# A change to a kernel

A Trainium2 kernel in raw Bass. Each change is traced through the code before it is run; then its result is given, and at the end why.

## The inputs

From the reference program:

~~~python
kernel_name = 'mk_gnn_preln_d1_gnn_r32_0dda8d'
_drawn_inputs = setup_inputs
def setup_inputs(seed: int=0):
    np.random.seed(seed)
    _w = jnp.asarray
    def _rec_inputs():
        import jax
        import jax.numpy as jnp
        _gk = jax.random.key(seed)
        x = -0.0001006 + 1 * jax.random.normal(jax.random.fold_in(_gk, 1), (3125, 96), jnp.float32)
        _s = jax.random.randint(jax.random.fold_in(_gk, 2), (50000,), 0, 3125, jnp.int32)
        _d = jax.random.randint(jax.random.fold_in(_gk, 3), (50000,), 0, 3125, jnp.int32)
        _loop = jnp.arange(3125, dtype=jnp.int32)
        src = jnp.concatenate([_s, _d, _loop])
        dst = jnp.concatenate([_d, _s, _loop])
        _o = jnp.argsort(dst, stable=True)
        src = src[_o]
        dst = dst[_o]
        edge_attr_17 = jax.random.uniform(jax.random.fold_in(_gk, 11), (103125, 17), jnp.float32, 0.0, 1)
        return (x, src, dst, edge_attr_17)
    x, src, dst, edge_attr_17 = _rec_inputs()
    def _L0_gnn_setup():
        import jax, jax.numpy as jnp
        import numpy as np
        N = 50000
        E = 25000
        D = 96
        ED = 17
        key = jax.random.key(seed)
        ks = jax.random.split(key, 12)
        x = jax.random.normal(ks[0], (N, D), dtype=jnp.float32)
        edge_index = jax.random.randint(ks[1], (2, E), 0, N, dtype=jnp.int64)
        edge_attr = jax.random.uniform(ks[2], (E, ED), dtype=jnp.float32)
        s = 1.0 / np.sqrt(ED)
        W1 = jax.random.uniform(ks[3], (D, ED), jnp.float32, -s, s)
        b1 = jax.random.uniform(ks[4], (D,), jnp.float32, -s, s)
        s = 1.0 / np.sqrt(D)
        W2 = jax.random.uniform(ks[5], (D, D), jnp.float32, -s, s)
        b2 = jax.random.uniform(ks[6], (D,), jnp.float32, -s, s)
        Ws = jax.random.uniform(ks[7], (D, D), jnp.float32, -s, s)
        bs = jax.random.uniform(ks[8], (D,), jnp.float32, -s, s)
        Wn = jax.random.uniform(ks[9], (D, D), jnp.float32, -s, s)
        bn = jax.random.uniform(ks[10], (D,), jnp.float32, -s, s)
        return {'x': x, 'edge_index': edge_index, 'edge_attr': edge_attr, 'W1': W1, 'b1': b1, 'W2': W2, 'b2': b2, 'Ws': Ws, 'bs': bs, 'Wn': Wn, 'bn': bn}
    _L0_gnn_all = _L0_gnn_setup()
    _L0_gnn_in = {k: v for k, v in _L0_gnn_all.items() if k in ('W1', 'b1', 'W2', 'b2', 'Ws', 'bs', 'Wn', 'bn')}
    del _L0_gnn_all
    return {'x': x, 'src': src, 'dst': dst, 'edge_attr_17': edge_attr_17, 'L0_gnn_W1': _L0_gnn_in['W1'], 'L0_gnn_b1': _L0_gnn_in['b1'], 'L0_gnn_W2': _L0_gnn_in['W2'], 'L0_gnn_b2': _L0_gnn_in['b2'], 'L0_gnn_Ws': _L0_gnn_in['Ws'], 'L0_gnn_bs': _L0_gnn_in['bs'], 'L0_gnn_Wn': _L0_gnn_in['Wn'], 'L0_gnn_bn': _L0_gnn_in['bn']}
def setup_inputs(seed=0):
    import zlib
    import numpy as np
    out = dict(_drawn_inputs(seed))
    spreads = {}
    factors = {}
    for name, (base, spread) in spreads.items():
        noise = np.random.default_rng([zlib.crc32(name.encode()), seed]).standard_normal(out[name].shape)
        drawn = base * np.exp(spread * noise) if base else spread * noise
        out[name] = jnp.asarray(drawn.astype(out[name].dtype))
    for name, factor in factors.items():
        out[name] = (out[name] * factor).astype(out[name].dtype)
    return out
~~~

## The kernel

This version passes the check below.

~~~python
import concourse.bass as bass
from concourse import mybir
from contextlib import ExitStack
N, D, ED, E = 3125, 96, 17, 103125
P = 128
TILE = P
BLOCK = 4
HALF = 4
HTILES = BLOCK * HALF
UNIT = 2 * HALF
TILES = -(-E // TILE)
BLOCKS = -(-TILES // BLOCK)
UNITS = BLOCKS // UNIT
REST = BLOCKS - UNITS * UNIT
HALVES = -(-BLOCKS // HALF)
TPAD = HALVES * HTILES
PADS = TPAD * TILE - E
BPAD = HALVES * HALF
PEG = (2, 2)
UPEG = sum(PEG)
PMAX = max(PEG)
WIN = 32
SWEEP = 512
SWEEPS = -(-N // SWEEP)
AGGW = SWEEPS * SWEEP
NP = 125
NC = N // NP
NQ = NC // 5
CHUNKS = [(0, 9), (9, 17), (17, NC)]
NPARTS = 3
A_PART = [0, 0, 0, 1, 1, 1, 2]
W_PART = [0, 1, 2, 0, 1, 2, 0]
KA = len(A_PART) * ED
KS = KA + NPARTS
assert AGGW >= N + WIN and KS <= P and 0 < REST <= HALF and TILES - UNITS * UNIT * BLOCK <= HTILES - PMAX
PICKS = PMAX * TILE
PICKS_LATE = 3
def peg_before(u, k):
    return UPEG * u + (0 if k else -PEG[0])
def peg_slices(k):
    work = [(j, c) for j in range(PEG[k]) for c in range(NC)]
    return [work[q * len(work) // HALF:(q + 1) * len(work) // HALF] for q in range(HALF)]
def peg_ends(k, q):
    return [j for j, c in peg_slices(k)[q] if c == NC - 1]
def peg_bank(k, j):
    return (j + k * PEG[0]) % 2
def peg_reuse(k, j):
    order = [peg_bank(a, b) for a in range(2) for b in range(PEG[a])] * 2
    at = UPEG + j + k * PEG[0]
    return next(d for d in range(1, at) if order[at - d] == order[at])
def gnn_layer(nc, x, src, src_rows, dst, attr, attr_rows, w1, w1_part, b1, w2, ws, wn, out):
    fp32, bf16, fp16, i32 = (mybir.dt.float32, mybir.dt.bfloat16, mybir.dt.float16, mybir.dt.int32)
    ALU = mybir.AluOpType
    ACT = mybir.ActivationFunctionType
    AX = mybir.AxisListType
    x_v = x.rearrange("(p c) f -> p c f", p=NP)
    out_v = out.rearrange("(p c) f -> p c f", p=NP)
    h_dram = nc.dram_tensor("h_rows", [N, D], fp32, kind="Internal").ap()
    h_v = h_dram.rearrange("(p c) f -> p c f", p=NP)
    with ExitStack() as ctx:
        def sb(name, shape, dt=fp32):
            return ctx.enter_context(nc.sbuf_tensor(name, shape, dt))
        def sem(name):
            return ctx.enter_context(nc.semaphore(name))
        def bank(name, dt=fp32):
            return ctx.enter_context(nc.psum_tensor(name, [P, 2048 // mybir.dt.size(dt)], dt))
        w1_sb = sb("w1_sb", [KS, D])
        w1_pick = sb("w1_pick", [KS, NPARTS])
        w1_hi = sb("w1_hi", [KS, D], bf16)
        w1_mid = sb("w1_mid", [KS, D], bf16)
        w1_r = sb("w1_r", [KS, D])
        w1_s = sb("w1_s", [KS, D], bf16)
        b1_sb = sb("b1_sb", [D, 1])
        w2_sb = sb("w2_sb", [D + 1, D])
        ws_sb = sb("ws_sb", [D + 2, D])
        wn_sb = sb("wn_sb", [D, D])
        x_sb = sb("x_sb", [NP, NC, D])
        h_sb = sb("h_sb", [NP, NC, D])
        tmp_n = sb("tmp_n", [NP, NC, D])
        stats = sb("stats", [NP, NC, 6])
        stat = sb("stat", [NP, 6, NC])
        h_part = sb("h_part", [NP, NPARTS, NC, D], bf16)
        hT = sb("hT", [D + 2, NC, NP])
        aggT = sb("aggT", [D, AGGW])
        dst_sb = sb("dst_sb", [P, TPAD], i32)
        dstf = sb("dstf", [P, TPAD])
        local = sb("local", [P, TPAD])
        off = sb("off", [P, TPAD])
        base_b = sb("base_b", [P, BPAD])
        base_i = sb("base_i", [1, BPAD], i32)
        outside = sb("outside", [P, 2])
        misfits = sb("misfits", [1, 1], i32)
        iota_i = sb("iota_i", [P, SWEEP], i32)
        iota_f = sb("iota_f", [P, SWEEP])
        diff = sb("diff", [P, P], i32)
        first_i = sb("first_i", [P, 1], i32)
        first = sb("first", [P, 1])
        ident = sb("ident", [P, P])
        ident_b = sb("ident_b", [P, P], bf16)
        ones = sb("ones", [P, P])
        eps = sb("eps", [P, 1])
        idx_sb = [sb(f"idx{k}", [P, HTILES], i32) for k in range(2)]
        srcb = [sb(f"srcb{k}", [NP, PICKS], i32) for k in range(2)]
        srcx = [sb(f"srcx{k}", [NP, PICKS], fp16) for k in range(2)]
        pick = [sb(f"pick{k}", [NP, NC, PICKS], bf16) for k in range(2)]
        nat = [sb(f"nat{k}", [P, HTILES, ED]) for k in range(2)]
        nat_r = sb("nat_r", [P, HTILES, ED])
        stack = [sb(f"stack{k}", [P, HTILES, KS], bf16) for k in range(2)]
        g_sb = [sb(f"gathered{k}", [P, HTILES, D]) for k in range(2)]
        stackT = [sb(f"stackT{k}", [KS, BLOCK * TILE], bf16) for k in range(2)]
        r_sb = [sb(f"relu{k}", [D + 1, BLOCK * TILE]) for k in range(2)]
        msg = [sb(f"msg{k}", [P, BLOCK, D]) for k in range(2)]
        hot = [sb(f"hot{k}", [P, BLOCK, WIN]) for k in range(2)]
        idx_one = sb("idx_one", [P, 1], i32)
        dst_one = sb("dst_one", [P, 1])
        nat_one = sb("nat_one", [P, ED])
        natT_one = sb("natT_one", [ED, TILE])
        hot_sweep = sb("hot_sweep", [P, SWEEP])
        ps_t = bank("ps_t", bf16)
        ps_l1 = [bank(f"ps_l1{k}") for k in range(2)]
        ps_l2 = [bank(f"ps_l2{k}") for k in range(2)]
        ps_ag = bank("ps_ag")
        ps_g = [bank(f"ps_g{k}") for k in range(2)]
        x_in = [sem(f"x_in{q}") for q in range(len(CHUNKS))]
        w_in, dst_in, h_out, stored = (sem(n) for n in ("w_in", "dst_in", "h_out", "stored"))
        v_step, a_step = sem("v_step"), sem("a_step")
        ones_set, iota_set, agg_zero, const_rows, idents = (
            sem(n) for n in ("ones_set", "iota_set", "agg_zero", "const_rows", "idents"))
        var_done, std_done, h_ready, hhi_done, hr_done, hmid_done, h_parts = (
            sem(n) for n in ("var_done", "std_done", "h_ready", "hhi_done", "hr_done", "hmid_done", "h_parts"))
        whi_done, wr_done, wmid_done, w1_ready = (sem(n) for n in ("whi_done", "wr_done", "wmid_done", "w1_ready"))
        base_read, own_rows = sem("base_read"), sem("own_rows")
        dstf_ready, base_ps, outside_ready, count_ps, flag_ready = (
            sem(n) for n in ("dstf_ready", "base_ps", "outside_ready", "count_ps", "flag_ready"))
        node_ps, node_sb = sem("node_ps"), sem("node_sb")
        idx_in = [sem(f"idx_in{k}") for k in range(2)]
        srcb_in = [sem(f"srcb_in{k}") for k in range(2)]
        nat_in = [sem(f"nat_in{k}") for k in range(2)]
        srcx_done, pick_done, ahi_done, ar_done, amid_done, stack_done = (
            sem(n) for n in ("srcx_done", "pick_done", "ahi_done", "ar_done", "amid_done", "stack_done"))
        gathered = [sem(f"gathered_in{s}") for s in range(UNIT)]
        t_done, copy_done, l1_done, relu_done, l2_done, msg_done = (
            sem(n) for n in ("t_done", "copy_done", "l1_done", "relu_done", "l2_done", "msg_done"))
        hot_done, scat_done, agg_done = (sem(n) for n in ("hot_done", "scat_done", "agg_done"))
        peg_done, evac_done = sem("peg_done"), sem("evac_done")
        out_ps, out_ready = sem("out_ps"), sem("out_ready")
        m_nat, m_idx, m_gather, m_t, m_copy, m_l1, m_relu, m_l2, m_msg, m_hot, m_scat, m_agg, m_dst, m_mask = (
            sem("m_" + n) for n in ("nat", "idx", "gather", "t", "copy", "l1", "relu", "l2", "msg", "hot", "scat",
                                    "agg", "dst", "mask"))
        block = ctx.enter_context(nc.Block())
        def known(i):
            return isinstance(i, int)
        def wait_count(eng, s, count):
            if not (known(count) and count < 1):
                eng.wait_ge(s, count)
        def landed(u, s):
            if known(u) and u < 0:
                return 0
            k, q = s // HALF, s % HALF
            each = max(0, min(BLOCK, HTILES - PEG[k] - q * BLOCK))
            first = BLOCK if k == 0 else each
            if known(u) and u == UNITS:
                each_last = max(0, min(BLOCK, TILES - (UNITS * UNIT + s) * BLOCK))
                return 16 * (first + each * (UNITS - 1) + each_last)
            return 16 * first + 16 * each * u
        def flag_on(eng):
            eng.wait_ge(flag_ready, 1)
            return eng.value_load(misfits[0:1, 0:1], min_val=0, max_val=TPAD * TILE)
        NODE_TASKS = -(-NC // 4)
        assert NODE_TASKS <= 2 * HALF
        ps_out = [ps_g[0], ps_g[1], ps_l1[0], ps_l1[1], ps_l2[0]]
        assert len(ps_out) == NQ
        @block.sync
        def _(sp):
            for q, (c0, c1) in enumerate(CHUNKS):
                sp.dma_start(x_sb[0:112, c0:c1], x_v[0:112, c0:c1]).then_inc(x_in[q], 16)
                sp.dma_start(x_sb[112:NP, c0:c1], x_v[112:NP, c0:c1]).then_inc(x_in[q], 16)
            def load_half(u, k):
                h = 2 * u + k
                wait_count(sp, ar_done, h - 1)
                sp.dma_start(nat[k][:, :, :], attr[h]).then_inc(nat_in[k], 16)
                wait_count(sp, srcx_done, h - 1)
                if not (known(u) and h == 0):
                    sp.dma_start(srcb[k][:, :], src_rows[bass.ds(h * HTILES + HTILES - PMAX, PMAX), :].rearrange("t e -> (t e)")
                             .unsqueeze(0).broadcast_to([NP, PICKS])).then_inc(srcb_in[k], 16)
                for q in range(HALF):
                    wait_count(sp, gathered[HALF * k + q], landed(u - 1, HALF * k + q))
                    sp.nop(nofuse=True)
                sp.dma_start(idx_sb[k][:, :], src[h]).then_inc(idx_in[k], 16)
            load_half(0, 0)
            load_half(0, 1)
            for q, (c0, c1) in enumerate(CHUNKS):
                sp.wait_ge(h_ready, q + 1)
                sp.dma_start(h_v[0:112, c0:c1], h_sb[0:112, c0:c1]).then_inc(h_out, 16)
                sp.dma_start(h_v[112:NP, c0:c1], h_sb[112:NP, c0:c1]).then_inc(h_out, 16)
            with sp.Fori(1, UNITS) as u:
                load_half(u, 0)
                load_half(u, 1)
            load_half(UNITS, 0)
            with sp.If(flag_on(sp) > 0):
                def load_tile(t):
                    wait_count(sp, m_gather, 16 * t)
                    sp.dma_start(idx_one[:, :], src_rows[bass.ds(t, 1), :].rearrange("t p -> p t")
                                 ).then_inc(m_idx, 16)
                    wait_count(sp, m_t, t)
                    sp.dma_start(nat_one[:, :], attr_rows[bass.ds(t * TILE, TILE), :]).then_inc(m_nat, 16)
                load_tile(0)
                with sp.Fori(1, TILES) as t:
                    load_tile(t)
            for q in range(NQ):
                sp.wait_ge(out_ready, q + 1)
                sp.dma_start(out_v[:, 5 * q:5 * q + 5], h_sb[:, 5 * q:5 * q + 5]).then_inc(stored, 16)
            sp.wait_ge(stored, 16 * NQ)
        @block.gpsimd
        def _(pool):
            pool.memset(ones[:, :], 1.0).then_inc(ones_set, 1)
            pool.iota(diff[:, :], [[1, P]], base=0, channel_multiplier=-1).then_inc(iota_set, 1)
            pool.iota(first_i[:, :], [[1, 1]], base=0, channel_multiplier=NC).then_inc(iota_set, 1)
            pool.iota(iota_i[:, :], [[1, SWEEP]], base=0, channel_multiplier=0).then_inc(iota_set, 1)
            pool.memset(aggT[:, :], 0.0).then_inc(agg_zero, 1)
            def gather(u, k, tiles):
                pool.wait_ge(idx_in[k], 16 * u + 16)
                wait_count(pool, msg_done, HALF * (2 * u + k - 1))
                pool.nop(nofuse=True)
                for j in range(tiles):
                    pool.indirect_dma_start(
                        g_sb[k][:, j, :], None, h_dram[:, :],
                        bass.IndirectOffsetOnAxis(ap=idx_sb[k][:, j:j + 1], axis=0)
                    ).then_inc(gathered[HALF * k + j // BLOCK], 16)
            pool.wait_ge(h_out, 32 * len(CHUNKS))
            gather(0, 0, HTILES)
            gather(0, 1, HTILES - PEG[1])
            with pool.Fori(1, UNITS) as u:
                gather(u, 0, HTILES - PEG[0])
                gather(u, 1, HTILES - PEG[1])
            gather(UNITS, 0, TILES - UNITS * UNIT * BLOCK)
            with pool.If(flag_on(pool) > 0):
                pool.wait_ge(msg_done, BLOCKS)
                def gather_tile(t):
                    wait_count(pool, m_msg, t)
                    pool.wait_ge(m_idx, 16 * t + 16)
                    pool.nop(nofuse=True)
                    pool.indirect_dma_start(
                        g_sb[0][:, 0, :], None, h_dram[:, :],
                        bass.IndirectOffsetOnAxis(ap=idx_one[:, :], axis=0)).then_inc(m_gather, 16)
                gather_tile(0)
                with pool.Fori(1, TILES) as t:
                    gather_tile(t)
        @block.scalar
        def _(act):
            a = nc.scalar
            act.dma_start(dst_sb[:, :], dst).then_inc(dst_in, 16)
            for t, w in ((w1_sb, w1), (w1_pick, w1_part), (b1_sb, b1), (w2_sb, w2), (ws_sb, ws), (wn_sb, wn)):
                act.dma_start(t[:, :], w).then_inc(w_in, 16)
            act.wait_ge(w_in, 96)
            a.copy(w1_hi[:, :], w1_sb[:, :]).then_inc(whi_done, 1)
            act.wait_ge(var_done, 1)
            a.activation(stat[:, 5, :], stat[:, 4, :], ACT.Sqrt, bias=eps[0:NP, 0:1],
                         scale=1.0 / D).then_inc(std_done, 1)
            act.wait_ge(wr_done, 1)
            a.copy(w1_mid[:, :], w1_r[:, :]).then_inc(wmid_done, 1)
            def attr_hi(u, k):
                act.wait_ge(nat_in[k], 16 * u + 16)
                wait_count(act, t_done, HALF * (2 * u + k - 1))
                a.copy(stack[k][:, :, 0:3 * ED].rearrange("p t (n f) -> p t n f", n=3),
                       nat[k][:, :, :].unsqueeze(2).broadcast_to([P, HTILES, 3, ED])).then_inc(ahi_done, 1)
            def attr_mid(u, k):
                act.wait_ge(ar_done, 2 * u + k + 1)
                a.copy(stack[k][:, :, 3 * ED:6 * ED].rearrange("p t (n f) -> p t n f", n=3),
                       nat_r[:, :, :].unsqueeze(2).broadcast_to([P, HTILES, 3, ED])).then_inc(amid_done, 1)
            def copy_stack(u, s):
                b = UNIT * u + s
                act.wait_ge(t_done, b + 1)
                wait_count(act, l1_done, b - 1)
                a.copy(stackT[s % 2][:, :], ps_t[0:KS, 0:BLOCK * TILE]).then_inc(copy_done, 1)
            def relu(u, s):
                b = UNIT * u + s
                act.wait_ge(l1_done, b + 1)
                wait_count(act, l2_done, b - 1)
                a.activation(r_sb[s % 2][0:D, :], ps_l1[s % 2][0:D, :], ACT.Relu).then_inc(relu_done, 1)
            def evacuate(u, k, j):
                act.wait_ge(peg_done, peg_before(u, k) + j + 1)
                wait_count(act, msg_done, HALF * (2 * u + k - 1))
                a.copy(g_sb[k][:, HTILES - PEG[k] + j, :], ps_g[peg_bank(k, j)][:, 0:D]).then_inc(evac_done, 1)
            def node_evacuate(i):
                act.wait_ge(node_ps, i + 1)
                n = min(4, NC - 4 * i)
                a.copy(hT[0:D, 4 * i:4 * i + n, :],
                       ps_g[i % 2][0:D, 0:n * NP].rearrange("p (c n) -> p c n", c=n)).then_inc(node_sb, 1)
            def turn(u, s, last=False):
                k, q = s // HALF, s % HALF
                eu, ek, eq = (u, k, q - 1) if q else (u, 0, HALF - 1) if k else (u - 1, 1, HALF - 1)
                if not (known(eu) and (eu < 0 or 2 * eu + ek == 0)) and not (last and q):
                    for j in peg_ends(ek, eq):
                        evacuate(eu, ek, j)
                if not last or s + 1 < REST:
                    copy_stack(*((u, s + 1) if s + 1 < UNIT else (u + 1, 0)))
                early = known(u) and u == 0 and s < HALF
                if early:
                    node_evacuate(2 * s)
                relu(u, s)
                if q == 0 and not last:
                    attr_hi(*((u + 1, 0) if k else (u, 1)))
                if q == 1 and not last:
                    attr_mid(*((u + 1, 0) if k else (u, 1)))
                if early and 2 * s + 1 < NODE_TASKS:
                    node_evacuate(2 * s + 1)
            attr_hi(0, 0)
            attr_mid(0, 0)
            copy_stack(0, 0)
            for s in range(UNIT):
                if s == 1:
                    a.copy(h_part[:, 0], h_sb[:, :, :]).then_inc(hhi_done, 1)
                if s == 3:
                    act.wait_ge(hr_done, 1)
                    a.copy(h_part[:, 1], tmp_n[:, :, :]).then_inc(hmid_done, 1)
                turn(0, s)
            with act.Fori(1, UNITS) as u:
                for s in range(UNIT):
                    turn(u, s)
            for s in range(REST):
                turn(UNITS, s, last=True)
            with act.If(flag_on(act) > 0):
                def tile_step(t):
                    act.wait_ge(m_t, t + 1)
                    wait_count(act, m_l1, t)
                    a.copy(natT_one[:, :], ps_l1[1][0:ED, 0:TILE]).then_inc(m_copy, 1)
                    act.wait_ge(m_l1, t + 1)
                    wait_count(act, m_l2, t)
                    a.activation(r_sb[0][0:D, 0:TILE], ps_l1[0][0:D, 0:TILE], ACT.Relu,
                                 bias=b1_sb[:, 0:1]).then_inc(m_relu, 1)
                tile_step(0)
                with act.Fori(1, TILES) as t:
                    tile_step(t)
        @block.tensor
        def _(pe):
            mm = nc.tensor.matmul
            pe.wait_ge(ones_set, 1)
            pe.wait_ge(dstf_ready, 1)
            mm(ps_l2[0][:, 0:BPAD], ones[0:1, :], dstf[0:1, 0:TPAD:BLOCK], start=True, stop=True).then_inc(base_ps, 1)
            pe.wait_ge(const_rows, 4)
            pe.wait_ge(idents, 2)
            pe.wait_ge(w_in, 96)
            pe.wait_ge(base_read, 1)
            pe.wait_ge(w1_ready, 1)
            def node_task(i):
                wait_count(pe, node_sb, i - 1)
                for c in range(min(4, NC - 4 * i)):
                    last = nc.tensor.transpose(ps_g[i % 2][0:D, c * NP:(c + 1) * NP], h_sb[:, 4 * i + c, :],
                                               ident[0:NP, 0:NP])
                last.then_inc(node_ps, 1)
            def own(q):
                for c in range(5):
                    mm(ps_out[q][0:NP, c * D:(c + 1) * D], hT[:, 5 * q + c, :], ws_sb[:, :],
                       start=(c == 0), stop=False)
            def transpose(u, s):
                b = UNIT * u + s
                if s % HALF == 0:
                    pe.wait_ge(stack_done, 2 * u + s // HALF + 1)
                wait_count(pe, copy_done, b)
                for j in range(BLOCK):
                    last = nc.tensor.transpose(ps_t[0:KS, j * TILE:(j + 1) * TILE],
                                               stack[s // HALF][:, (s % HALF) * BLOCK + j, :], ident_b[:, :])
                last.then_inc(t_done, 1)
            def layer1(u, s):
                b = UNIT * u + s
                pe.wait_ge(copy_done, b + 1)
                wait_count(pe, relu_done, b - 1)
                mm(ps_l1[s % 2][0:D, :], w1_s[:, :], stackT[s % 2][:, :], start=True, stop=True).then_inc(l1_done, 1)
            def layer2(u, s):
                b = UNIT * u + s
                pe.wait_ge(relu_done, b + 1)
                wait_count(pe, msg_done, b - 1)
                for j in range(BLOCK):
                    last = mm(ps_l2[s % 2][:, j * D:(j + 1) * D], r_sb[s % 2][:, j * TILE:(j + 1) * TILE],
                              w2_sb[:, :], start=True, stop=True)
                last.then_inc(l2_done, 1)
            def scatter(u, s):
                b = UNIT * u + s
                pe.wait_ge(msg_done, b + 1)
                pe.wait_ge(hot_done, b + 1)
                wait_count(pe, agg_done, b)
                for j in range(BLOCK):
                    last = mm(ps_ag[0:D, 0:WIN], msg[s % 2][:, j, :], hot[s % 2][:, j, :],
                              start=(j == 0), stop=(j == BLOCK - 1))
                last.then_inc(scat_done, 1)
            def gather(u, s):
                k, q = s // HALF, s % HALF
                if q == 0:
                    pe.wait_ge(pick_done, 2 * u + k + 1)
                for j, c in peg_slices(k)[q]:
                    ps = ps_g[peg_bank(k, j)]
                    if c == 0:
                        wait_count(pe, evac_done, peg_before(u, k) + j - peg_reuse(k, j) + 1)
                    at = PMAX - PEG[k] + j
                    for n in range(NPARTS):
                        last = mm(ps[:, 0:D], pick[k][:, c, at * TILE:(at + 1) * TILE], h_part[:, n, c, :],
                                  start=(c == 0 and n == 0), stop=(c == NC - 1 and n == NPARTS - 1))
                    if c == NC - 1:
                        last.then_inc(peg_done, 1)
            def turn(u, s, last=False):
                if not last or s + 1 < REST:
                    transpose(*((u, s + 1) if s + 1 < UNIT else (u + 1, 0)))
                early = known(u) and u == 0 and s < HALF
                if early:
                    node_task(2 * s)
                layer1(u, s)
                if not (known(u) and UNIT * u + s < 1):
                    layer2(*((u, s - 1) if s >= 1 else (u - 1, s + UNIT - 1)))
                if not (known(u) and UNIT * u + s < 2):
                    scatter(*((u, s - 2) if s >= 2 else (u - 1, s + UNIT - 2)))
                if early:
                    if 2 * s + 1 < NODE_TASKS:
                        node_task(2 * s + 1)
                elif not last:
                    gather(u, s)
            transpose(0, 0)
            for s in range(UNIT):
                if s == 0:
                    pe.wait_ge(h_ready, len(CHUNKS))
                if s == HALF:
                    pe.wait_ge(h_parts, 1)
                    pe.wait_ge(node_sb, NODE_TASKS)
                    pe.wait_ge(outside_ready, 1)
                    for k in range(2):
                        last = mm(ps_g[1][0:1, 0:1], outside[:, k:k + 1], ones[:, 0:1], start=(k == 0), stop=(k == 1))
                    last.then_inc(count_ps, 1)
                if s == HALF + 1:
                    pe.wait_ge(flag_ready, 1)
                turn(0, s)
            with pe.Fori(1, UNITS) as u:
                for s in range(UNIT):
                    turn(u, s)
            pe.wait_ge(own_rows, 1)
            for s in range(REST):
                turn(UNITS, s, last=True)
                if s == 0:
                    pe.wait_ge(evac_done, peg_before(UNITS, 0))
                    own(0)
                    own(1)
            layer2(UNITS, REST - 1)
            scatter(UNITS, REST - 2)
            pe.wait_ge(relu_done, BLOCKS)
            own(2)
            own(3)
            pe.wait_ge(msg_done, BLOCKS - 1)
            own(4)
            scatter(UNITS, REST - 1)
            with pe.If(flag_on(pe) > 0):
                pe.wait_ge(agg_done, BLOCKS)
                def tile_step(t):
                    pe.wait_ge(m_nat, 16 * t + 16)
                    wait_count(pe, m_copy, t)
                    nc.tensor.transpose(ps_l1[1][0:ED, 0:TILE], nat_one[:, :], ident[:, :]).then_inc(m_t, 1)
                    pe.wait_ge(m_copy, t + 1)
                    wait_count(pe, m_relu, t)
                    mm(ps_l1[0][0:D, 0:TILE], w1_sb[0:ED, :], natT_one[:, :], start=True, stop=True).then_inc(m_l1, 1)
                    pe.wait_ge(m_relu, t + 1)
                    wait_count(pe, m_msg, t)
                    mm(ps_l2[0][:, 0:D], r_sb[0][:, 0:TILE], w2_sb[:, :], start=True, stop=True).then_inc(m_l2, 1)
                    pe.wait_ge(m_msg, t + 1)
                    for w in range(SWEEPS):
                        pe.wait_ge(m_hot, SWEEPS * t + w + 1)
                        wait_count(pe, m_agg, SWEEPS * t + w)
                        mm(ps_ag[0:D, :], msg[0][:, 0, :], hot_sweep[:, :], start=True, stop=True).then_inc(m_scat, 1)
                tile_step(0)
                with pe.Fori(1, TILES) as t:
                    tile_step(t)
                pe.wait_ge(m_agg, SWEEPS * TILES)
                for q in range(2, NQ):
                    own(q)
            pe.wait_ge(agg_done, BLOCKS)
            for q in range(NQ):
                for c in range(5):
                    last = mm(ps_out[q][0:NP, c * D:(c + 1) * D], aggT[:, 5 * q + c:N:NC], wn_sb[:, :],
                              start=False, stop=(c == 4))
                last.then_inc(out_ps, 1)
        @block.vector
        def _(dve):
            v = nc.vector
            steps = [0]
            def step(ins):
                steps[0] += 1
                ins.then_inc(v_step, 1)
                dve.wait_ge(v_step, steps[0])
            v.memset(eps[:, :], 1e-5)
            for k in range(2):
                v.memset(r_sb[k][D:D + 1, :], 1.0).then_inc(const_rows, 1)
                v.memset(stack[k][:, :, KA:KS], 1.0).then_inc(const_rows, 1)
            for q, (c0, c1) in enumerate(CHUNKS):
                dve.wait_ge(x_in[q], 32)
                for c in range(c0, c1):
                    last = v.bn_stats(stats[:, c, :], x_sb[:, c, :])
            step(last)
            mean_e, mean_o = stats[:, :, 1], stats[:, :, 4]
            v.tensor_tensor(stat[:, 0, :], mean_e, mean_o, ALU.add)
            step(v.tensor_tensor(stat[:, 1, :], mean_e, mean_o, ALU.subtract))
            v.tensor_tensor(stat[:, 2, :], stats[:, :, 2], stats[:, :, 5], ALU.add)
            step(v.tensor_tensor(stat[:, 3, :], stat[:, 1, :], stat[:, 1, :], ALU.mult))
            v.scalar_tensor_tensor(stat[:, 4, :], stat[:, 3, :], D / 4.0, stat[:, 2, :], ALU.mult,
                                   ALU.add).then_inc(var_done, 1)
            v.tensor_scalar(stat[:, 1, :], stat[:, 0, :], 0.5, None, ALU.mult)
            dve.wait_ge(std_done, 1)
            step(v.reciprocal(stat[:, 3, :], stat[:, 5, :]))
            for c0, c1 in CHUNKS:
                for c in range(c0, c1):
                    last = v.tensor_scalar(tmp_n[:, c, :], x_sb[:, c, :], stat[:, 1, c:c + 1], stat[:, 3, c:c + 1],
                                           ALU.subtract, ALU.mult)
                step(last)
                v.tensor_scalar(h_sb[:, c0:c1, :], tmp_n[:, c0:c1, :], 0.0, None, ALU.max).then_inc(h_ready, 1)
            dve.wait_ge(iota_set, 3)
            v.tensor_scalar(ident[:, :], diff[:, :], 0.0, None, ALU.is_equal).then_inc(idents, 1)
            v.tensor_scalar(ident_b[:, :], diff[:, :], 0.0, None, ALU.is_equal).then_inc(idents, 1)
            v.tensor_copy(first[:, :], first_i[:, :]).then_inc(srcx_done, 1)
            v.tensor_copy(iota_f[:, :], iota_i[:, :]).then_inc(pick_done, 1)
            dve.wait_ge(dst_in, 16)
            v.tensor_copy(dstf[:, :], dst_sb[:, :]).then_inc(dstf_ready, 1)
            dve.wait_ge(base_ps, 1)
            v.tensor_scalar(base_b[:, :], ps_l2[0][:, 0:BPAD], 0.0, None, ALU.max).then_inc(base_read, 1)
            dve.wait_ge(base_read, 1)
            step(v.tensor_copy(base_i[:, :], base_b[0:1, :]))
            step(v.tensor_tensor(local[:, :].rearrange("p (g j) -> p g j", j=BLOCK),
                                 dstf[:, :].rearrange("p (g j) -> p g j", j=BLOCK),
                                 base_b[:, :].unsqueeze(2).broadcast_to([P, BPAD, BLOCK]), ALU.subtract))
            dve.wait_ge(whi_done, 1)
            v.tensor_tensor(w1_r[:, :], w1_sb[:, :], w1_hi[:, :], ALU.subtract).then_inc(wr_done, 1)
            def attr_r(u, k):
                h = 2 * u + k
                dve.wait_ge(ahi_done, h + 1)
                wait_count(dve, amid_done, h)
                v.tensor_tensor(nat_r[:, :, :], nat[k][:, :, :], stack[k][:, :, 0:ED],
                                ALU.subtract).then_inc(ar_done, 1)
            def attr_lo(u, k):
                h = 2 * u + k
                dve.wait_ge(amid_done, h + 1)
                v.tensor_tensor(stack[k][:, :, 6 * ED:7 * ED], nat_r[:, :, :], stack[k][:, :, 3 * ED:4 * ED],
                                ALU.subtract).then_inc(stack_done, 1)
            def src_offsets(u, k):
                h = 2 * u + k
                dve.wait_ge(srcb_in[k], 16 * (u + k))
                wait_count(dve, pick_done, h - 1)
                v.tensor_scalar(srcx[k][:, :], srcb[k][:, :], first[0:NP, 0:1], None,
                                ALU.subtract).then_inc(srcx_done, 1)
                dve.wait_ge(srcx_done, h + 1)
            def picks(u, k, q, part):
                h = 2 * u + k
                if q == 0 and part == 0:
                    wait_count(dve, peg_done, peg_before(u - 1, k) + PEG[k])
                cols = slice((PMAX - PEG[k]) * TILE, PICKS)
                c0, c1 = NC * q // HALF, NC * (q + 1) // HALF
                mid = c1 - PICKS_LATE
                for c in range(mid, c1) if part else range(c0, mid):
                    last = v.tensor_scalar(pick[k][:, c, cols], srcx[k][:, cols], float(c), None, ALU.is_equal)
                if q == HALF - 1 and part:
                    last.then_inc(pick_done, 1)
            def message(u, s):
                b, k, q = UNIT * u + s, s // HALF, s % HALF
                dve.wait_ge(l2_done, b + 1)
                dve.wait_ge(gathered[s], landed(u, s))
                if q == HALF - 1:
                    wait_count(dve, evac_done, peg_before(u, k) + PEG[k])
                wait_count(dve, scat_done, b - 1)
                v.tensor_tensor(msg[s % 2][:, :, :],
                                ps_l2[s % 2][:, 0:BLOCK * D].rearrange("p (j f) -> p j f", j=BLOCK),
                                g_sb[k][:, q * BLOCK:(q + 1) * BLOCK, :], ALU.mult).then_inc(msg_done, 1)
            def one_hot(u, s):
                b = UNIT * u + s
                wait_count(dve, scat_done, b - 1)
                v.tensor_tensor(hot[s % 2][:, :, :],
                                local[:, bass.ds(b * BLOCK, BLOCK)].unsqueeze(2).broadcast_to([P, BLOCK, WIN]),
                                iota_f[:, 0:WIN].unsqueeze(1).broadcast_to([P, BLOCK, WIN]),
                                ALU.is_equal).then_inc(hot_done, 1)
            def window(u, s):
                return dve.value_load(base_i[0:1, bass.ds(UNIT * u + s, 1)], min_val=0, max_val=N - 1)
            def aggregate(u, s, at):
                b = UNIT * u + s
                dve.wait_ge(scat_done, b + 1)
                wait_count(dve, agg_done, b)
                win = aggT[:, bass.ds(at, WIN)]
                v.tensor_tensor(win, win, ps_ag[0:D, 0:WIN], ALU.add).then_inc(agg_done, 1)
            def turn(u, s, last=False):
                q = s % HALF
                nu, nk = (u, 1) if s < HALF else (u + 1, 0)
                pu, ps = (u, s - 1) if s else (u - 1, UNIT - 1)
                qu, qs = (u, s - 2) if s >= 2 else (u - 1, s + UNIT - 2)
                adds = not (known(u) and UNIT * u + s < 2)
                before = not (known(u) and UNIT * u + s == 0)
                more = not last and not (known(u) and u == UNITS)
                if before:
                    message(pu, ps)
                if q == 0 and more:
                    src_offsets(nu, nk)
                if q == 1 and more:
                    attr_r(nu, nk)
                if q == 2 and more:
                    attr_lo(nu, nk)
                if before:
                    one_hot(pu, ps)
                if more:
                    picks(nu, nk, q, 0)
                if adds:
                    at = window(qu, qs)
                if more:
                    picks(nu, nk, q, 1)
                if adds:
                    aggregate(qu, qs, at)
            attr_r(0, 0)
            dve.wait_ge(wmid_done, 1)
            step(v.tensor_tensor(w1_r[:, :], w1_r[:, :], w1_mid[:, :], ALU.subtract))
            step(v.tensor_scalar(w1_r[:, :], w1_r[:, :], w1_pick[:, 2:3], None, ALU.mult))
            step(v.scalar_tensor_tensor(w1_r[:, :], w1_mid[:, :], w1_pick[:, 1:2], w1_r[:, :], ALU.mult, ALU.add))
            v.scalar_tensor_tensor(w1_s[:, :], w1_hi[:, :], w1_pick[:, 0:1], w1_r[:, :], ALU.mult,
                                   ALU.add).then_inc(w1_ready, 1)
            attr_lo(0, 0)
            dve.wait_ge(agg_zero, 1)
            for s in range(UNIT):
                if s == 1:
                    step(v.tensor_scalar(off[:, :], local[:, :], float(WIN), 0.0, ALU.is_ge, ALU.add,
                                         accum_out=outside[:, 0:1]))
                    v.tensor_scalar(off[:, :], local[:, :], 0.0, 0.0, ALU.is_lt, ALU.add,
                                    accum_out=outside[:, 1:2]).then_inc(outside_ready, 1)
                if s == 5:
                    dve.wait_ge(count_ps, 1)
                    v.tensor_scalar(misfits[:, :], ps_g[1][0:1, 0:1], float(-PADS), None,
                                    ALU.add).then_inc(flag_ready, 1)
                if s == 6:
                    v.memset(hT[D:D + 2, :, :], 1.0).then_inc(own_rows, 1)
                if s == 2:
                    dve.wait_ge(hhi_done, 1)
                    v.tensor_tensor(tmp_n[:, :, :], h_sb[:, :, :], h_part[:, 0], ALU.subtract).then_inc(hr_done, 1)
                if s == 4:
                    dve.wait_ge(hmid_done, 1)
                    v.tensor_tensor(h_part[:, 2], tmp_n[:, :, :], h_part[:, 1], ALU.subtract).then_inc(h_parts, 1)
                turn(0, s)
            with dve.Fori(1, UNITS) as u:
                for s in range(UNIT):
                    turn(u, s)
            for s in range(REST):
                turn(UNITS, s, last=True)
            message(UNITS, REST - 1)
            one_hot(UNITS, REST - 1)
            for b in range(BLOCKS - 2, BLOCKS):
                aggregate(b // UNIT, b % UNIT, window(b // UNIT, b % UNIT))
            with dve.If(flag_on(dve) > 0):
                dve.wait_ge(agg_done, BLOCKS)
                masks = [0]
                def mask(ins):
                    masks[0] += 1
                    ins.then_inc(m_mask, 1)
                    dve.wait_ge(m_mask, masks[0])
                mask(v.tensor_scalar(off[:, :], local[:, :], 0.0, None, ALU.is_ge))
                mask(v.scalar_tensor_tensor(off[:, :], local[:, :], float(WIN), off[:, :], ALU.is_lt, ALU.mult))
                mask(v.tensor_scalar(local[:, :], dstf[:, :], 1.0, None, ALU.add))
                mask(v.tensor_tensor(off[:, :], off[:, :], local[:, :], ALU.mult))
                mask(v.tensor_tensor(dstf[:, :], dstf[:, :], off[:, :], ALU.subtract))
                def tile_step(t):
                    v.tensor_copy(dst_one[:, :], dstf[:, bass.ds(t, 1)]).then_inc(m_dst, 1)
                    dve.wait_ge(m_l2, t + 1)
                    dve.wait_ge(m_gather, 16 * t + 16)
                    wait_count(dve, m_scat, SWEEPS * t)
                    v.tensor_tensor(msg[0][:, 0, :], ps_l2[0][:, 0:D], g_sb[0][:, 0, :],
                                    ALU.mult).then_inc(m_msg, 1)
                    dve.wait_ge(m_dst, t + 1)
                    for w in range(SWEEPS):
                        wait_count(dve, m_scat, SWEEPS * t + w)
                        v.tensor_scalar(hot_sweep[:, :], iota_f[:, :], dst_one[:, 0:1], float(-w * SWEEP),
                                        ALU.subtract, ALU.is_equal).then_inc(m_hot, 1)
                        dve.wait_ge(m_scat, SWEEPS * t + w + 1)
                        wait_count(dve, m_agg, SWEEPS * t + w)
                        win = aggT[:, w * SWEEP:(w + 1) * SWEEP]
                        v.tensor_tensor(win, win, ps_ag[0:D, :], ALU.add).then_inc(m_agg, 1)
                tile_step(0)
                with dve.Fori(1, TILES) as t:
                    tile_step(t)
            for q in range(NQ):
                dve.wait_ge(out_ps, q + 1)
                cs = slice(5 * q, 5 * q + 5)
                v.scalar_tensor_tensor(h_sb[:, cs, :], ps_out[q][0:NP, 0:5 * D].rearrange("p (c f) -> p c f", c=5),
                                       0.0, x_sb[:, cs, :], ALU.max, ALU.add).then_inc(out_ready, 1)
def kernel(x, src, dst, edge_attr_17, L0_gnn_W1, L0_gnn_b1, L0_gnn_W2, L0_gnn_b2, L0_gnn_Ws, L0_gnn_bs,
           L0_gnn_Wn, L0_gnn_bn):
    import numpy as np
    import concourse.bacc as bacc
    from concourse.bass_utils import run_bass_kernel_spmd
    def padded(a, fill):
        a = np.asarray(a)
        return np.concatenate([a, np.full((PADS, *a.shape[1:]), fill, a.dtype)])
    def by_half(a, fill):
        a = padded(a, fill)
        return np.ascontiguousarray(a.reshape(HALVES, HTILES, TILE, *a.shape[1:]).swapaxes(1, 2))
    src_h, dst_h = by_half(src, 0), by_half(dst, -1)
    b1, b2, bs, bn = (np.asarray(b)[None, :] for b in (L0_gnn_b1, L0_gnn_b2, L0_gnn_bs, L0_gnn_bn))
    w1_t = np.asarray(L0_gnn_W1).T
    parts = np.concatenate([np.repeat(W_PART, ED), np.arange(NPARTS)])
    arrays = {
        "x_in": np.ascontiguousarray(x),
        "src_half": src_h,
        "src_rows": padded(src, 0).reshape(TPAD, TILE),
        "dst_tiles": np.ascontiguousarray(dst_h.swapaxes(0, 1).reshape(TILE, TPAD)),
        "attr_half": by_half(edge_attr_17, 0),
        "attr_rows": padded(edge_attr_17, 0),
        "w1_rows": np.concatenate([w1_t] * len(W_PART) + [b1] * NPARTS),
        "w1_part": (parts[:, None] == np.arange(NPARTS)[None, :]).astype(np.float32),
        "b1_col": np.ascontiguousarray(b1.T),
        "w2_t": np.concatenate([np.asarray(L0_gnn_W2).T, b2]),
        "ws_t": np.concatenate([np.asarray(L0_gnn_Ws).T, bs, bn]),
        "wn_t": np.ascontiguousarray(np.asarray(L0_gnn_Wn).T),
    }
    nc = bacc.Bacc("TRN2", target_bir_lowering=False, num_devices=1)
    args = [nc.dram_tensor(n, a.shape, mybir.dt.from_np(a.dtype), kind="ExternalInput").ap()
            for n, a in arrays.items()]
    out = nc.dram_tensor("out_rows", [N, D], mybir.dt.float32, kind="ExternalOutput").ap()
    gnn_layer(nc, *args, out)
    r = run_bass_kernel_spmd(nc, [arrays], core_ids=[0])
    return r.results[0]["out_rows"]
~~~

## The check

Each version is built for the chip and then run in the instruction-level simulator with its race detector on. The run must end, and the outputs must be finite and agree with the reference within bounds. A version can fail by a data race, a semaphore race, a deadlock, NaN or inf, wrong values, a read of memory that it has not written, or a refusal by the build. The simulator fills memory that was never written with NaN and refuses most reads of bytes that still belong to an earlier tile.

## Change 1, to the kernel above

~~~diff
--- before.py
+++ after.py
@@ -27,6 +27,7 @@
 NC = N // NP
 NQ = NC // 5
 CHUNKS = [(0, 9), (9, 17), (17, NC)]
+POOL_COLS, ACT_COLS = 2, 2
 NPARTS = 3
 A_PART = [0, 0, 0, 1, 1, 1, 2]
 W_PART = [0, 1, 2, 0, 1, 2, 0]
@@ -98,7 +99,7 @@
         ident = sb("ident", [P, P])
         ident_b = sb("ident_b", [P, P], bf16)
         ones = sb("ones", [P, P])
-        eps = sb("eps", [P, 1])
+        eps = sb("eps", [P, 2])
         idx_sb = [sb(f"idx{k}", [P, HTILES], i32) for k in range(2)]
         srcb = [sb(f"srcb{k}", [NP, PICKS], i32) for k in range(2)]
         srcx = [sb(f"srcx{k}", [NP, PICKS], fp16) for k in range(2)]
@@ -123,13 +124,13 @@
         ps_g = [bank(f"ps_g{k}") for k in range(2)]
         x_in = [sem(f"x_in{q}") for q in range(len(CHUNKS))]
         w_in, dst_in, h_out, stored = (sem(n) for n in ("w_in", "dst_in", "h_out", "stored"))
-        v_step, a_step = sem("v_step"), sem("a_step")
+        v_step, p_step = sem("v_step"), sem("p_step")
         ones_set, iota_set, agg_zero, const_rows, idents = (
             sem(n) for n in ("ones_set", "iota_set", "agg_zero", "const_rows", "idents"))
-        var_done, std_done, h_ready, hhi_done, hr_done, hmid_done, h_parts = (
-            sem(n) for n in ("var_done", "std_done", "h_ready", "hhi_done", "hr_done", "hmid_done", "h_parts"))
+        var_done, std_done, scale_done, mean_done, shift_done, h_ready, hhi_done, hr_done, hmid_done, h_parts = (
+            sem(n) for n in ("var_done", "std_done", "scale_done", "mean_done", "shift_done", "h_ready", "hhi_done", "hr_done", "hmid_done", "h_parts"))
         whi_done, wr_done, wmid_done, w1_ready = (sem(n) for n in ("whi_done", "wr_done", "wmid_done", "w1_ready"))
-        base_read, own_rows = sem("base_read"), sem("own_rows")
+        base_read, own_rows, eps_set = sem("base_read"), sem("own_rows"), sem("eps_set")
         dstf_ready, base_ps, outside_ready, count_ps, flag_ready = (
             sem(n) for n in ("dstf_ready", "base_ps", "outside_ready", "count_ps", "flag_ready"))
         node_ps, node_sb = sem("node_ps"), sem("node_sb")
@@ -190,7 +191,7 @@
             load_half(0, 0)
             load_half(0, 1)
             for q, (c0, c1) in enumerate(CHUNKS):
-                sp.wait_ge(h_ready, q + 1)
+                sp.wait_ge(h_ready, 3 * q + 3)
                 sp.dma_start(h_v[0:112, c0:c1], h_sb[0:112, c0:c1]).then_inc(h_out, 16)
                 sp.dma_start(h_v[112:NP, c0:c1], h_sb[112:NP, c0:c1]).then_inc(h_out, 16)
             with sp.Fori(1, UNITS) as u:
@@ -227,6 +228,16 @@
                         g_sb[k][:, j, :], None, h_dram[:, :],
                         bass.IndirectOffsetOnAxis(ap=idx_sb[k][:, j:j + 1], axis=0)
                     ).then_inc(gathered[HALF * k + j // BLOCK], 16)
+            pool.wait_ge(scale_done, 1)
+            for q, (c0, c1) in enumerate(CHUNKS):
+                p0 = c1 - POOL_COLS
+                for c in range(p0, c1):
+                    last = nc.gpsimd.tensor_scalar(tmp_n[:, c, :], x_sb[:, c, :], stat[:, 1, c:c + 1], stat[:, 3, c:c + 1],
+                                                   ALU.subtract, ALU.mult)
+                last.then_inc(p_step, 1)
+                pool.wait_ge(p_step, q + 1)
+                nc.gpsimd.tensor_scalar(h_sb[:, p0:c1, :], tmp_n[:, p0:c1, :], 0.0, None,
+                                        ALU.max).then_inc(h_ready, 1)
             pool.wait_ge(h_out, 32 * len(CHUNKS))
             gather(0, 0, HTILES)
             gather(0, 1, HTILES - PEG[1])
@@ -249,14 +260,23 @@
         @block.scalar
         def _(act):
             a = nc.scalar
+            act.wait_ge(eps_set, 1)
+            a.activation(eps[:, 1:2], eps[:, 0:1], ACT.Sqrt)
             act.dma_start(dst_sb[:, :], dst).then_inc(dst_in, 16)
             for t, w in ((w1_sb, w1), (w1_pick, w1_part), (b1_sb, b1), (w2_sb, w2), (ws_sb, ws), (wn_sb, wn)):
                 act.dma_start(t[:, :], w).then_inc(w_in, 16)
-            act.wait_ge(w_in, 96)
-            a.copy(w1_hi[:, :], w1_sb[:, :]).then_inc(whi_done, 1)
             act.wait_ge(var_done, 1)
             a.activation(stat[:, 5, :], stat[:, 4, :], ACT.Sqrt, bias=eps[0:NP, 0:1],
                          scale=1.0 / D).then_inc(std_done, 1)
+            act.wait_ge(shift_done, 1)
+            for c0, c1 in CHUNKS:
+                a1 = c1 - POOL_COLS
+                for c in range(a1 - ACT_COLS, a1):
+                    last = a.activation(h_sb[:, c, :], x_sb[:, c, :], ACT.Relu, bias=stat[:, 0, c:c + 1],
+                                        scale=stat[:, 3, c:c + 1])
+                last.then_inc(h_ready, 1)
+            act.wait_ge(w_in, 96)
+            a.copy(w1_hi[:, :], w1_sb[:, :]).then_inc(whi_done, 1)
             act.wait_ge(wr_done, 1)
             a.copy(w1_mid[:, :], w1_r[:, :]).then_inc(wmid_done, 1)
             def attr_hi(u, k):
@@ -417,7 +437,7 @@
             transpose(0, 0)
             for s in range(UNIT):
                 if s == 0:
-                    pe.wait_ge(h_ready, len(CHUNKS))
+                    pe.wait_ge(h_ready, 3 * len(CHUNKS))
                 if s == HALF:
                     pe.wait_ge(h_parts, 1)
                     pe.wait_ge(node_sb, NODE_TASKS)
@@ -483,7 +503,7 @@
                 steps[0] += 1
                 ins.then_inc(v_step, 1)
                 dve.wait_ge(v_step, steps[0])
-            v.memset(eps[:, :], 1e-5)
+            v.memset(eps[:, 0:1], 1e-5).then_inc(eps_set, 1)
             for k in range(2):
                 v.memset(r_sb[k][D:D + 1, :], 1.0).then_inc(const_rows, 1)
                 v.memset(stack[k][:, :, KA:KS], 1.0).then_inc(const_rows, 1)
@@ -499,10 +519,15 @@
             step(v.tensor_tensor(stat[:, 3, :], stat[:, 1, :], stat[:, 1, :], ALU.mult))
             v.scalar_tensor_tensor(stat[:, 4, :], stat[:, 3, :], D / 4.0, stat[:, 2, :], ALU.mult,
                                    ALU.add).then_inc(var_done, 1)
-            v.tensor_scalar(stat[:, 1, :], stat[:, 0, :], 0.5, None, ALU.mult)
+            v.tensor_scalar(stat[:, 1, :], stat[:, 0, :], 0.5, None, ALU.mult).then_inc(mean_done, 1)
+            dve.wait_ge(mean_done, 1)
             dve.wait_ge(std_done, 1)
-            step(v.reciprocal(stat[:, 3, :], stat[:, 5, :]))
+            v.reciprocal(stat[:, 3, :], stat[:, 5, :]).then_inc(scale_done, 1)
+            dve.wait_ge(scale_done, 1)
+            v.scalar_tensor_tensor(stat[:, 0, :], stat[:, 1, :], -1.0, stat[:, 3, :], ALU.mult,
+                                   ALU.mult).then_inc(shift_done, 1)
             for c0, c1 in CHUNKS:
+                c1 -= POOL_COLS + ACT_COLS
                 for c in range(c0, c1):
                     last = v.tensor_scalar(tmp_n[:, c, :], x_sb[:, c, :], stat[:, 1, c:c + 1], stat[:, 3, c:c + 1],
                                            ALU.subtract, ALU.mult)
~~~

### Trace

1. The hunks in order.
   - New constants `POOL_COLS, ACT_COLS = 2, 2`.
   - `eps` grows from `[P, 1]` to `[P, 2]`.
   - `a_step` becomes `p_step`. `scale_done`, `mean_done`, `shift_done` and `eps_set` are new.
   - SP's wait on `h_ready` goes from `q + 1` to `3 * q + 3`.
   - GpSimd normalises the last 2 columns of each chunk (`tmp_n`, `h_sb`) and increments `h_ready`.
   - ScalarE runs a Sqrt on `eps`, moves the `w_in` wait and the `w1_hi` copy later, and does 2 columns per chunk with Relu, incrementing `h_ready`.
   - PE's wait on `h_ready` becomes 9.
   - VectorE signals `eps_set`, `mean_done`, `scale_done` and `shift_done`, rewrites `stat[:, 0, :]`, and shortens each chunk by 4 columns.

2. Column coverage. The chunks are (0, 9), (9, 17), (17, 25). VectorE takes 0..4, 9..12, 17..20. ScalarE takes `a1 - 2 .. a1`: 5,6; 13,14; 21,22. GpSimd takes 7,8; 15,16; 23,24. All 25 columns are written once. In VectorE's loop `c1` is lowered before both the column loop and the `h_sb[:, c0:c1, :]` write, so its slice stays inside its share. Coverage is complete.

3. `eps`. Who writes column 0 before ScalarE reads it? `v.memset(eps[:, 0:1], 1e-5).then_inc(eps_set, 1)` does, and `act.wait_ge(eps_set, 1)` stands before the read. Column 1 is written by ScalarE and nobody reads it. The later bias reads only column 0. Closed.

4. `stat` rows. Row 1 (mean) is written with `mean_done`, and VectorE waits for that before the reciprocal is issued. The reciprocal signals `scale_done`, so GpSimd's `pool.wait_ge(scale_done, 1)` covers rows 1 and 3. Row 0 is rewritten by `v.scalar_tensor_tensor(stat[:, 0, :], ...)` after `mean_done`, whose instruction was row 0's last reader. The operands, row 1 and row 3, are covered by `mean_done` and `scale_done`. The value is -mean * rstd, and ScalarE computes Relu(x * rstd - mean * rstd), the same function. ScalarE waits for `shift_done`, behind the reciprocal. VectorE's column loop reads rows 1 and 3, both already waited for. Closed.

5. `x_sb` for the new readers. VectorE waited `x_in[q]` at 32 for each chunk before its statistics, and `scale_done` and `shift_done` follow from those. Every DMA write of `x_sb` is therefore ordered before GpSimd and ScalarE read it.

6. New GpSimd operands. `tmp_n`, `x_sb`, `stat` and `h_sb` are all in SBUF, and none is in PSUM. The two pointer scalars are both fp32. The relu step reads `tmp_n` after `pool.wait_ge(p_step, q + 1)`, and `p_step` goes 1, 2, 3 from GpSimd alone. The increment sits on the second column's instruction. The Trainium skill's GPSIMD page says each core works on its own 16 partitions and starts instruction N+1 when it finishes its share of N, so the first column is done on a core before its share of the second ends. Closed.

7. Moved ScalarE lines. Does moving `w_in` and the `w1_hi` copy make a cycle? VectorE waits `whi_done` only after its three `h_ready` increments and `base_read`. ScalarE needs `shift_done`, which VectorE gives earlier. PE's `base_ps` needs `dstf_ready`, whose `dst_in` DMA is issued on ScalarE right after `eps_set`. GpSimd's `h_out` wait needs SP, which needs `h_ready` counts, and GpSimd gives its three before that wait. The iotas and memsets also precede the new GpSimd block. No cycle.

8. The increments of `h_ready`: VectorE 1 per chunk, ScalarE 1 per chunk, GpSimd 1 per chunk, 9 in total. PE waits 9, which only all nine can meet. SP's last wait is also 9, so the third store is ordered behind all of them.

9. SP's first wait, `sp.wait_ge(h_ready, 3)` for q = 0. Can it be met by something other than one increment from each engine? VectorE's loop runs its three chunks with no wait on ScalarE or GpSimd: only `step(last)` on `v_step`. So VectorE alone can bring `h_ready` to 3 with GpSimd and ScalarE at 0. Two from VectorE plus one from ScalarE also do it. GpSimd's three and ScalarE's three run free as well. No line holds any engine at a chunk until the others arrive.

10. What follows for the data: SP then issues `sp.dma_start(h_v[0:112, c0:c1], h_sb[0:112, c0:c1])` over columns 0..8, which include 5, 6 of ScalarE and 7, 8 of GpSimd. With VectorE's three increments alone those writes may be outstanding. The middle trip, wait 6 for q = 1, has the same hole: 3 from VectorE and 3 from ScalarE meet it with GpSimd still at 0, while columns 15, 16 belong to GpSimd. The last trip is sound. In the old code `h_ready` had one incrementing engine in order, so `q + 1` named one chunk.

11. Could timing make the order hold in practice? The Trainium skill's overview states that the engines are independent processors and synchronise only through semaphores. ScalarE at roughly (96+335)/1.2 ns per column and VectorE with 5, 4, 4 columns finish at different rates, so the first three arrivals are not one from each. In any case the wait is ambiguous by structure, whatever the schedule.

12. Remaining places. `h_part[:, 0]` is copied from `h_sb` on ScalarE at s = 1, after `node_evacuate(0)`, whose `node_ps` follows PE's wait for 9: ordered. VectorE's overwrite of `tmp_n` at s = 2 waits `hhi_done`, behind the same chain, so GpSimd's reads of `tmp_n` are over. `a_step` has no use left in the code. SBUF grows by 4 bytes per partition.

13. Weighing. The `eps`, `stat`, `x_sb`, `tmp_n` and cycle questions close. The fault is SP's intermediate waits 3 and 6 on a semaphore that three unordered engines increment. It is present on every schedule as a wait that different increments can meet. The unordered read of `h_sb` by the store is its consequence. The semaphore race is forecast as the first report, with a data race on `h_sb` as the second candidate.

Verdict before the run: it fails with a semaphore race (chance of passing: 4 in 100).

### Result

The version failed with a semaphore race.

~~~text
SemaphoreRace: SP (I-72) waits for semaphore $119 h_ready >= 3, which can be met by Activation (I-520) (incremented it to 1), Activation (I-522) (incremented it to 2), Activation (I-524) (incremented it to 3) and also by Activation (I-520) (incremented it to 1), DVE (I-1967) (incremented it to 4), Pool (I-235) (incremented it to 5): on hardware the wait may pass after either.
~~~

## Trying a fix

Steps 9 and 10 found this. For SP's `h_ready >= 3`, the message pairs Activation's I-520, I-522 and I-524 with I-520, DVE's I-1967 and Pool's I-235. A repair needs one semaphore per chunk, so that 3 counts exactly one increment from each engine.

~~~diff
--- before.py
+++ after.py
@@ -128,6 +128,7 @@
         ones_set, iota_set, agg_zero, const_rows, idents = (
             sem(n) for n in ("ones_set", "iota_set", "agg_zero", "const_rows", "idents"))
-        var_done, std_done, scale_done, mean_done, shift_done, h_ready, hhi_done, hr_done, hmid_done, h_parts = (
-            sem(n) for n in ("var_done", "std_done", "scale_done", "mean_done", "shift_done", "h_ready", "hhi_done", "hr_done", "hmid_done", "h_parts"))
+        h_ready = [sem(f"h_ready{q}") for q in range(len(CHUNKS))]
+        var_done, std_done, scale_done, mean_done, shift_done, hhi_done, hr_done, hmid_done, h_parts = (
+            sem(n) for n in ("var_done", "std_done", "scale_done", "mean_done", "shift_done", "hhi_done", "hr_done", "hmid_done", "h_parts"))
         whi_done, wr_done, wmid_done, w1_ready = (sem(n) for n in ("whi_done", "wr_done", "wmid_done", "w1_ready"))
         base_read, own_rows, eps_set = sem("base_read"), sem("own_rows"), sem("eps_set")
@@ -192,5 +193,5 @@
             load_half(0, 1)
             for q, (c0, c1) in enumerate(CHUNKS):
-                sp.wait_ge(h_ready, 3 * q + 3)
+                sp.wait_ge(h_ready[q], 3)
                 sp.dma_start(h_v[0:112, c0:c1], h_sb[0:112, c0:c1]).then_inc(h_out, 16)
                 sp.dma_start(h_v[112:NP, c0:c1], h_sb[112:NP, c0:c1]).then_inc(h_out, 16)
@@ -238,5 +239,5 @@
                 pool.wait_ge(p_step, q + 1)
                 nc.gpsimd.tensor_scalar(h_sb[:, p0:c1, :], tmp_n[:, p0:c1, :], 0.0, None,
-                                        ALU.max).then_inc(h_ready, 1)
+                                        ALU.max).then_inc(h_ready[q], 1)
             pool.wait_ge(h_out, 32 * len(CHUNKS))
             gather(0, 0, HTILES)
@@ -270,10 +271,10 @@
                          scale=1.0 / D).then_inc(std_done, 1)
             act.wait_ge(shift_done, 1)
-            for c0, c1 in CHUNKS:
+            for q, (c0, c1) in enumerate(CHUNKS):
                 a1 = c1 - POOL_COLS
                 for c in range(a1 - ACT_COLS, a1):
                     last = a.activation(h_sb[:, c, :], x_sb[:, c, :], ACT.Relu, bias=stat[:, 0, c:c + 1],
                                         scale=stat[:, 3, c:c + 1])
-                last.then_inc(h_ready, 1)
+                last.then_inc(h_ready[q], 1)
             act.wait_ge(w_in, 96)
             a.copy(w1_hi[:, :], w1_sb[:, :]).then_inc(whi_done, 1)
@@ -438,5 +439,6 @@
             for s in range(UNIT):
                 if s == 0:
-                    pe.wait_ge(h_ready, 3 * len(CHUNKS))
+                    for q in range(len(CHUNKS)):
+                        pe.wait_ge(h_ready[q], 3)
                 if s == HALF:
                     pe.wait_ge(h_parts, 1)
@@ -527,5 +529,5 @@
             v.scalar_tensor_tensor(stat[:, 0, :], stat[:, 1, :], -1.0, stat[:, 3, :], ALU.mult,
                                    ALU.mult).then_inc(shift_done, 1)
-            for c0, c1 in CHUNKS:
+            for q, (c0, c1) in enumerate(CHUNKS):
                 c1 -= POOL_COLS + ACT_COLS
                 for c in range(c0, c1):
@@ -533,5 +535,5 @@
                                            ALU.subtract, ALU.mult)
                 step(last)
-                v.tensor_scalar(h_sb[:, c0:c1, :], tmp_n[:, c0:c1, :], 0.0, None, ALU.max).then_inc(h_ready, 1)
+                v.tensor_scalar(h_sb[:, c0:c1, :], tmp_n[:, c0:c1, :], 0.0, None, ALU.max).then_inc(h_ready[q], 1)
             dve.wait_ge(iota_set, 3)
             v.tensor_scalar(ident[:, :], diff[:, :], 0.0, None, ALU.is_equal).then_inc(idents, 1)
~~~

Each `h_ready[q]` receives exactly three increments, one per engine, so a wait for 3 has only one way to pass, and each store follows all three writers of its chunk. PE still waits for all nine increments. The patch adds two semaphores and no new dependency cycle. The remaining risk is a second fault hidden behind the first report, perhaps in the new GpSimd or ScalarE operands; the orderings traced there hold. Chance of passing: 88 in 100.

The patched version passed the check.

The run confirms the cause. The patch cures the fault: each `h_ready[q]` collects one increment per engine, three in all, and a wait for 3 needs them all. It keeps the split of the columns over three engines; the cost is two more semaphores. It mends the q = 1 wait too, which the message did not name. One semaphore per chunk is not the only repair, as the text before the patch has it: one semaphore per engine, with SP waiting for `q + 1` on each, would also make every count name one chunk. The patched version was not run on a chip.

## Why change 1 failed

The rule is the message's: different increments must not be able to meet one wait. An increment that the wait did not count is harmless if it is ordered after the wait, or after the increments that the wait counted. Before the change VectorE alone incremented `h_ready`, in order, so each count named one chunk.

A chip could be harmed: the Trainium skill's overview says engines run in parallel and synchronise only through semaphores, so incomplete rows could reach `h_rows`, which the gathers read (not run).

The trace in hindsight. The forecast was right. Steps 9 and 10 decided it, and they hold. Step 9 names VectorE alone first and adds that ScalarE's three increments run free as well, which is the case that the message shows. Step 11's claim that the first three arrivals "are not one from each" was an estimate from rates; the reported counts agree. The result settles the ambiguity at the wait for 3; the same hole at 6 follows from the code, not from the message. The patched version shares no `h_ready` semaphore between chunks, and it keeps the `eps`, `stat` and GpSimd column work that steps 3 to 6 closed.

To carry over. When work signalled by one engine is split over several, check every intermediate wait on the shared semaphore: a total such as 3 per chunk names one increment from each engine only if something paces them, and otherwise only the final total is unambiguous.
